# A change to a kernel

A Trainium2 kernel in raw Bass. Each change is traced through the code before it is run; then its result is given, and at the end why.

## The inputs

From the reference program:

~~~python
kernel_name = 'mk_gnn_ffn_d4_gnn_r16_ae2ca6'
~~~

The reference program's inputs, by name, type and shape:

~~~text
x: float32 [3125, 256]
src: int32 [100000]
dst: int32 [100000]
edge_attr_2: float32 [100000, 2]
edge_attr_3: float32 [100000, 3]
edge_weight: float32 [100000]
L0_gnn_W: float32 [256, 256]
L0_gnn_b: float32 [256]
L0_gnn_W1: float32 [256, 256]
L0_gnn_b1: float32 [256]
L0_gnn_W2: float32 [256, 256]
L0_gnn_b2: float32 [256]
L0_ffn_router_w: float32 [8, 256]
L0_ffn_w1: float32 [8, 256, 256]
L0_ffn_b1: float32 [8, 256]
L0_ffn_w2: float32 [8, 256, 256]
L0_ffn_b2: float32 [8, 256]
L1_gnn_W_forward: float32 [64, 256]
L1_gnn_W_reverse: float32 [64, 256]
L1_gnn_attn_forward: float32 [1, 4, 64]
L1_ffn_Wr: float32 [256, 8]
L1_ffn_br: float32 [8]
L1_ffn_ln_g: float32 [8, 256]
L1_ffn_ln_b: float32 [8, 256]
L1_ffn_W1: float32 [8, 256, 1024]
L1_ffn_b1: float32 [8, 1024]
L1_ffn_W2: float32 [8, 1024, 256]
L1_ffn_b2: float32 [8, 256]
L2_gnn_W: float32 [256, 256]
L2_gnn_a_src: float32 [8, 32]
L2_gnn_a_dst: float32 [8, 32]
L2_gnn_edge_W: float32 [256, 3]
L2_gnn_edge_b: float32 [256]
L2_gnn_bias: float32 [256]
L2_ffn_Wg: float32 [8, 256]
L2_ffn_bg: float32 [8]
L2_ffn_W1: float32 [8, 1024, 256]
L2_ffn_b1: float32 [8, 1024]
L2_ffn_W2: float32 [8, 256, 1024]
L2_ffn_b2: float32 [8, 256]
L3_gnn_W: float32 [3, 256, 256]
L3_gnn_b: float32 [3, 256]
L3_ffn_gate_w: float32 [256, 8]
L3_ffn_gate_b: float32 [8]
L3_ffn_w1: float32 [8, 256, 1024]
L3_ffn_b1: float32 [8, 1024]
L3_ffn_w2: float32 [8, 1024, 256]
L3_ffn_b2: float32 [8, 256]
~~~

## The kernel

This version passes the check below. Parts that the changes do not touch are left out, as marked.

~~~python
import math
from contextlib import ExitStack
import numpy as np
import concourse.bass as bass
from concourse import mybir
F32 = mybir.dt.float32
BF16 = mybir.dt.bfloat16
I32 = mybir.dt.int32
ALU = mybir.AluOpType
ACT = mybir.ActivationFunctionType
AX = mybir.AxisListType
P = 128
N = 3125
D = 256
KD = D // P
NB = -(-N // P)
# ... lines 17 to 26 stand in the diff
HEADS1, F1 = 4, 64
HEADS2, F2 = 8, 32
UN = 5
CT = 5
CH = CT * P
CHUNKS = NB // CT
HALF = CH // 2
BANK = (0, 1, 2, 3, 1)
CAPACITY = max(1, math.ceil(1.25 * N / EXPERTS))
BIG = 1.0e30
# ... lines 37 to 41 left out
RB = {"L1": 304, "L2": 312, "L3": 320}
PARAMS = 328
class Phase:
    def __init__(self, nc, label):
        self.nc, self.label, self.stack, self.sems = nc, label, ExitStack(), []
    def sem(self, name):
        s = self.stack.enter_context(self.nc.semaphore(f"{self.label}_{name}"))
        self.sems.append(s)
        return s
# ... lines 51 to 56 left out
                def _(pool):
                    for s in self.sems:
                        pool.sem_clear(s)
        self.stack.close()
        return False
class Steps:
    def __init__(self, eng, sem):
        self.eng, self.sem, self.base, self.n = eng, sem, 0, 0
    def at(self, base):
        self.base, self.n = base, 0
    def then(self, ins):
        ins.then_inc(self.sem, 1)
        self.n += 1
        self.eng.wait_ge(self.sem, self.base + self.n)
def cols(t, start, count):
    return t[:, bass.ds(start, count)]
def view3(ap, b):
# ... lines 74 to 79 stand in the diff
            (S.ends_d, 1, S.sorted_d, RW, S.raw_d), (S.ends_s, 0, S.sorted_s, 4, S.raw_s))):
        tag = "sd"[which]
        endi = A[:, 0:2 * EC].bitcast(I32)
        bini = A[:, 2 * EC:3 * EC].bitcast(I32)
        binf = A[:, 3 * EC:4 * EC]
        ones = A[:, 4 * EC:5 * EC]
        mask = A[:, 5 * EC:6 * EC]
        cum = A[:, 6 * EC:7 * EC]
        prod = A[:, 7 * EC:8 * EC]
        slot = H[:, 0:EC]
        sloti = H[:, EC:2 * EC].bitcast(I32)
# ... lines 91 to 102 left out
        rec = S.CW[:, 0:EC * width]
        rec3 = view3(rec, width)
        pad = S.T[:, 0:NT * width // 2]
        with Phase(nc, f"rank{tag}") as ph:
            s_load, s_pad, s_fill = ph.sem("edges_loaded"), ph.sem("pad_record_made"), ph.sem("pads_stored")
            s_dve, s_tot, s_cum = ph.sem("vector_step"), ph.sem("totals_ready"), ph.sem("prefix_ready")
            s_iota = ph.sem("tile_numbers")
            with nc.Block() as block:
# ... lines 111 to 121 left out
                def _(pool):
                    pool.iota(tiln.bitcast(I32), [[1, NT]], base=0, channel_multiplier=0).then_inc(s_iota, 1)
                @block.vector
                def _(dve):
# ... lines 126 to 189 left out
                    st.at(third + NB - 1)
                    st.then(dve.tensor_copy(ends, tilf[0:1, :]))
                @block.tensor
                def _(pe):
# ... lines 194 to 231 stand in the diff
        with nc.Block() as block:
            @block.sync
            def _(sp):
                sp.dma_start(S.rec_d, S.sorted_d[0:P * NT, :].rearrange("(p t) w -> p (t w)", p=P)).then_inc(s_load, 16)
                sp.dma_start(S.rec_s, S.sorted_s[0:P * NT, :].rearrange("(p t) w -> p (t w)", p=P)).then_inc(s_load, 16)
                sp.wait_ge(s_load, 32)
def degrees(nc, S):
    rec = view3(S.rec_s, 4)
# ... lines 240 to 242 left out
    with Phase(nc, "degree") as ph:
        s_tile, s_hot, s_mm, s_dve = (ph.sem(n) for n in ("tiles_spread", "one_hots_made", "tiles_multiplied", "vector_step"))
        s_row, s_deg, s_root = ph.sem("tile_row_ready"), ph.sem("degrees_ready"), ph.sem("roots_ready")
        with nc.Block() as block:
# ... lines 247 to 278 left out
            def _(act):
                act.wait_ge(s_deg, 1)
                act.activation(S.dinv, S.dinv, ACT.Sqrt).then_inc(s_root, 1)
                act.activation(S.out_norm, S.out_norm, ACT.Sqrt).then_inc(s_root, 1)
            @block.tensor
            def _(pe):
                pe.sem_inc(s_mm, 4)
# ... lines 286 to 289 left out
                def tile(b, t, start, stop):
                    pe.wait_ge(s_hot, t + 1)
                    pe.matmul(S.ps[:, 2, 0:2 * NB], row[:, b, :], hit[:, b, :],
                              start=start, stop=stop).then_inc(s_mm, 1)
                for b in range(4):
                    tile(b, b, b == 0, False)
                with pe.Fori(1, NT // 4 - 1) as i:
                    for b in range(4):
# ... lines 298 to 314 stand in the diff
    with nc.Block() as block:
        @block.vector
        def _(dve):
            dve.memset(S.A, 0.0)
def aggregate(nc, S, label, rec, width, ends, weighted):
    clear_accumulator(nc, S)
    G = S.T[:, 0:U * D].rearrange("p (b n) -> p b n", b=U)
    IB = S.T[:, U * D:U * D + U].bitcast(I32)
    hot = S.T[:, U * D + U:U * D + U + 4 * P].rearrange("p (b n) -> p b n", b=4)
# ... lines 324 to 339 stand in the diff
                def add(i, b):
                    t = i * U + b
                    dve.wait_ge(s_mm, t + U + 1)
                    n = dve.value_load(ends[0:1, bass.ds(t, 1)], min_val=0, max_val=NB - 1)
                    a = S.A[:, bass.ds(n * AW, D)]
# ... lines 345 to 358 stand in the diff
                with pe.Fori(0, LOOPS) as i:
                    for b in range(U):
                        pe.wait_ge(s_rows[b], gathered + i * 16 + 16)
                        pe.wait_ge(s_hot, i * U + b + 1)
# ... lines 363 to 395 stand in the diff
    allmax = S.T[:, 5 * NT + 4:5 * NT + 8]
    neg = S.T[:, 5 * NT + 8:5 * NT + 12]
    with Phase(nc, "l1softmax") as ph:
        s_dve, s_top, s_all, s_neg, s_exp = (ph.sem(n) for n in ("vector_step", "partition_maxima", "maxima", "negated", "exponentials"))
        with nc.Block() as block:
            @block.vector
            def _(dve):
# ... lines 403 to 408 left out
                dve.tensor_reduce(top, C3[:, :, 0:4].rearrange("p t n -> p n t"), AX.X, ALU.max).then_inc(s_top, 1)
# ... lines 410 to 414 left out
            def _(pool):
                pool.wait_ge(s_top, 1)
                pool.partition_all_reduce(allmax, top, P, S.RMAX).then_inc(s_all, 1)
            @block.scalar
            def _(act):
                act.wait_ge(s_neg, 1)
                for h in range(HEADS1):
                    act.activation(C3[:, :, h:h + 1], C3[:, :, h:h + 1], ACT.Exp, bias=neg[:, h:h + 1]).then_inc(s_exp, 1)
# ... lines 423 to 467 stand in the diff
                                      spread(m[:, b % 4, :].unsqueeze(1), [P, HEADS1, F1]),
                                      spread(p, [P, HEADS1, F1]), ALU.mult).then_inc(s_ready, 1)
                def add(i, b):
                    t = i * U + b
                    dve.wait_ge(s_mm, t + U + 1)
                    n = dve.value_load(S.ends_d[0:1, bass.ds(t, 1)], min_val=0, max_val=NB - 1)
                    a = S.A[:, bass.ds(n * AW, AW)]
# ... lines 475 to 488 stand in the diff
                with pe.Fori(0, LOOPS) as i:
# ... lines 490 to 531 stand in the diff
            "logits_T", "logits_T_copied", "logits_spread", "tile_maxima", "logits_stored"))
# ... lines 533 to 544 stand in the diff
                dve.memset(negb, -BIG).then_inc(s_c, 1)
                dve.tensor_copy(idb, S.ident).then_inc(s_c, 1)
                dve.tensor_copy(sel, spread(S.ident[0:8, 0:8].unsqueeze(2), [8, 8, P])).then_inc(s_c, 1)
                dve.wait_ge(s_c, 4)
                def one_hot(i, b):
                    dve.tensor_scalar(hot[:, b % 2, :], S.iota, word(rec, RW, i * U + b, 1), None,
                                      ALU.is_equal).then_inc(s_hot, 1)
                def logits(i, b):
                    t, j = i * U + b, b % 2
                    dve.wait_ge(s_dst, t + 1)
                    dve.wait_ge(s_relu, t + 1)
                    dve.tensor_tensor(prod[:, j, :], ps[:, 2 + j, 0:D], enc[:, j, :], ALU.mult).then_inc(s_prod, 1)
                    dve.wait_ge(s_prod, t + 1)
                    dve.tensor_reduce(dots[:, j, :], prod[:, j, :].rearrange("p (h f) -> p h f", h=HEADS2),
                                      AX.X, ALU.add).then_inc(s_dots, 1)
                    dve.wait_ge(s_dots, t + 1)
                    dve.wait_ge(s_rows[b], gathered + i * 16 + 16)
                    dve.tensor_tensor(dots[:, j, :], dots[:, j, :], G[:, b, :], ALU.add).then_inc(s_sum, 1)
                    dve.wait_ge(s_sum, t + 1)
                    dve.wait_ge(s_store, t + 1)
                    dve.tensor_tensor(al[:, j, :], dots[:, j, :], ps[:, 2 + j, D:AW], ALU.add).then_inc(s_al, 1)
                def maxima(i, b):
                    t, j = i * U + b, b % 2
                    dve.wait_ge(s_spread, t + 1)
                    dve.tensor_reduce(tm[:, j, :], ps[:, 4 + 2 * j:6 + 2 * j, :].rearrange("p k (h n) -> p (k h) n", h=4),
# ... lines 570 to 580 stand in the diff
                pe.wait_ge(s_w, 16)
# ... lines 582 to 624 stand in the diff
                    act.wait_ge(s_enc, t + 1)
                    act.activation(enc[:, j, :], ps[:, j, 2 * P:2 * P + D], ACT.Relu).then_inc(s_relu, 1)
# ... lines 627 to 636 stand in the diff
            @block.vector
            def _(dve):
                st = Steps(dve, s_dve)
                tmp = S.T[:, 0:NT * 4]
                for part in (C[:, 0:NT * 4], C[:, NT * 4:NT * 8], M):
                    v = tmp[:, 0:part.shape[-1]]
                    st.then(dve.tensor_scalar(v, part, 0.2, None, ALU.mult))
                    st.then(dve.tensor_tensor(part, part, v, ALU.max))
def attend_nodes(nc, S):
# ... lines 646 to 667 stand in the diff
                    dve.wait_ge(s_m, t + 1)
                    dve.tensor_tensor(z[:, j, :], cols(C, t * 8, 8), ps[:, 2 + j, 0:8],
                                      ALU.subtract).then_inc(s_z, 1)
                def weigh(i, b):
                    t, j = i * U + b, b % 2
                    dve.wait_ge(s_ex, t + 1)
                    dve.wait_ge(s_rows[b], gathered + i * 16 + 16)
# ... lines 675 to 678 left out
                def add(i, b):
                    t = i * U + b
                    dve.wait_ge(s_mm, t + U + 1)
                    n = dve.value_load(S.ends_d[0:1, bass.ds(t, 1)], min_val=0, max_val=NB - 1)
                    a = S.A[:, bass.ds(n * AW, AW)]
# ... lines 684 to 698 stand in the diff
                    n = pe.value_load(S.ends_d[0:1, bass.ds(t, 1)], min_val=0, max_val=NB - 1)
                    pe.matmul(ps[:, 2 + j, 0:8], hotT[:, j, :], cols(M, n * 8, 8),
                              start=True, stop=True).then_inc(s_m, 1)
# ... lines 702 to 712 stand in the diff
                    t, j = i * U + b, b % 2
                    act.wait_ge(s_tr, t + 1)
                    act.copy(hotT[:, j, :], ps[:, j, 0:P]).then_inc(s_hotT, 1)
                def exps(i, b):
# ... lines 717 to 724 stand in the diff
    tmp, tmp2 = S.T[:, 200:200 + NB], S.T[:, 240:240 + NB]
    with Phase(nc, label) as ph:
        s_stat, s_dve, s_var, s_root = (ph.sem(n) for n in ("tile_stats", "vector_step", "variances", "roots"))
        with nc.Block() as block:
            @block.vector
            def _(dve):
                with dve.Fori(0, NB) as t:
                    dve.bn_stats(cols(stats, t * 6, 6), cols(S.X, t * D, D)).then_inc(s_stat, 1)
# ... lines 733 to 742 left out
                dve.tensor_scalar(tmp2, tmp, EPS, None, ALU.add).then_inc(s_var, 1)
# ... lines 744 to 752 left out
            def _(act):
                for n in range(1 + again):
                    act.wait_ge(s_var, n + 1)
                    act.activation(S.inv2, tmp2, ACT.Sqrt).then_inc(s_root, 1)
def project(nc, S, label, scratch, prepare, prepare_steps, width, weights, finish, finish_steps,
            stores=(), keep=None, loads=(), out_width=AW):
    take = buffers(scratch)
    rows, rowsT, out = take(UN, D), take(UN, D), take(UN, out_width)
    ps = S.ps
# ... lines 762 to 765 left out
        s_rows, s_tr, s_rowsT, s_prod, s_out, s_fin, s_prep = (ph.sem(n) for n in (
            "rows_ready", "transposed", "transposed_copied", "multiplied", "finished", "finish_step", "prepare_step"))
# ... lines 768 to 851 left out
def moe_prepare(nc, S, layer, residual=False):
# ... lines 853 to 855 left out
    bias = S.PRM[:, RB[layer]:RB[layer] + EXPERTS] if layer in RB else None
# ... lines 857 to 876 left out
    take = buffers(S.H)
# ... lines 878 to 884 left out
        s_dve, s_exp, s_in, s_chosen, s_count = (ph.sem(x) for x in ("vector_step", "exponentials", "shifted", "chosen", "counts"))
# ... lines 886 to 945 left out
            def _(act):
                act.wait_ge(s_in, 1) if layer in ("L0", "L1", "L2", "L3") else None
                if layer == "L2":
                    act.activation(v2, v2, ACT.Exp).then_inc(s_exp, 1)
                else:
                    act.activation(prob, work, ACT.Exp).then_inc(s_exp, 1)
            @block.tensor
            def _(pe):
                if layer == "L3":
                    pe.wait_ge(s_chosen, 1)
                    pe.matmul(S.ps[:, 0, 0:n], S.before, first, start=True, stop=True)
                    pe.matmul(S.ps[:, 1, 0:n], S.ones, first, start=True, stop=True).then_inc(s_count, 1)
def experts(nc, S, layer, hidden, func, w1, w2, b2, target):
    MT = hidden // P
# ... lines 960 to 967 left out
    ps = S.ps
    per_expert = CHUNKS * CT
    with Phase(nc, f"{layer}experts") as ph:
        s_w = [ph.sem(f"weights_{q}") for q in range(2)]
        s_x, s_h, s_hT, s_y, s_yb, s_add = (ph.sem(x) for x in ("scaled_tokens", "hidden", "hidden_T", "outputs", "biased", "added"))
        with nc.Block() as block:
# ... lines 974 to 1028 left out
            def _(dve):
                dve.sem_inc(s_yb, 2)
                dve.sem_inc(s_add, 1)
                with dve.Fori(0, EXPERTS // 2) as pair:
                    for q in range(2):
                        def scale(c):
                            for k in range(KD):
                                col = (pair * 2 + q) * KD + k
                                last = dve.tensor_scalar(xe[:, k, :], x3[:, k, bass.ds(c * CH, CH)],
# ... lines 1038 to 1056 left out
def build(nc, a, out):
# ... lines 1058 to 1060 left out
    S.sorted_d = dram("edges_by_destination", (P * NT + EC, RW))
    S.sorted_s = dram("edges_by_source", (P * NT + EC, 4))
    S.rows256 = dram("node_rows_256", (NP, D))
    S.rows128 = dram("node_rows_128", (NP, P))
    S.rows8 = dram("node_rows_8", (NP, 8))
    S.in_ends, S.raw_d, S.raw_s, S.in_edge_w = a["ends"], a["records_d"], a["records_s"], a["edge_w"]
    with ExitStack() as ctx:
        def sb(name, width, dtype=F32, parts=P):
            return ctx.enter_context(nc.sbuf_tensor(name, [parts, width], dtype))[:, :]
        S.X, S.H, S.T = sb("X", NB * D), sb("H", NB * AW), sb("T", KD * NP)
# ... lines 1071 to 1076 stand in the diff
        (S.mean, S.rstd, S.rstd2, S.inv2, S.dinv, S.out_deg, S.out_norm, S.in_norm, S.both) = (
# ... lines 1078 to 1085 stand in the diff
    ownf = S.A[:, P + 1:P + 2]
    with Phase(nc, "start") as ph:
        s_load, s_iota, s_dve = ph.sem("loaded"), ph.sem("numbers"), ph.sem("vector_step")
        with nc.Block() as block:
            @block.sync
            def _(sp):
                sp.dma_start(S.X, a["x"]).then_inc(s_load, 16)
                sp.dma_start(S.PRM, a["params"]).then_inc(s_load, 16)
                sp.wait_ge(s_load, 32)
            @block.gpsimd
            def _(pool):
                pool.iota(numbers, [[1, P]], base=0, channel_multiplier=0).then_inc(s_iota, 1)
                pool.iota(own, [[0, 1]], base=0, channel_multiplier=1).then_inc(s_iota, 1)
# ... lines 1099 to 1139 left out
        s_load, s_mm, s_dve = ph.sem("loaded"), ph.sem("folded"), ph.sem("copied")
        with nc.Block() as block:
            @block.sync
            def _(sp):
                for dst, src in loads:
                    sp.dma_start(dst, src).then_inc(s_load, 16)
                sp.wait_ge(s_load, 16 * len(loads))
# ... lines 1147 to 1157 left out
            def _(dve):
                dve.wait_ge(s_mm, 1)
                first = min(at for _, _, at in pairs)
                dve.tensor_copy(W[:, :, first:width], S.ps[:, 0:KD, first:width]).then_inc(s_dve, 1)
                dve.wait_ge(s_dve, 1)
def second_graph(nc, S, a):
    layer_stats(nc, S, "L1gstats")
    width = P + 2 * HEADS1
# ... lines 1166 to 1179 left out
        s_dve, s_count, s_root = ph.sem("vector_step"), ph.sem("counts"), ph.sem("roots")
        with nc.Block() as block:
            @block.scalar
            def _(act):
                act.wait_ge(s_count, 1)
                act.activation(S.in_norm, S.in_norm, ACT.Sqrt).then_inc(s_root, 1)
            @block.vector
            def _(dve):
                st = Steps(dve, s_dve)
                count = view3(S.A, AW)[:, :, D + HEADS1:D + HEADS1 + 1].rearrange("p t a -> p (t a)")
                dve.tensor_scalar(S.in_norm, count, 1.0, None, ALU.max).then_inc(s_count, 1)
                dve.wait_ge(s_root, 1)
                st.then(dve.reciprocal(S.in_norm, S.in_norm))
def normalise_heads(nc, S, label, heads, guard, bias=None):
# ... lines 1194 to 1197 left out
        s_dve, s_load = ph.sem("vector_step"), ph.sem("bias_loaded")
        with nc.Block() as block:
            @block.sync
            def _(sp):
                if bias is not None:
                    sp.dma_start(brow, bias).then_inc(s_load, 16)
                    sp.wait_ge(s_load, 16)
# ... lines 1205 to 1222 left out
    width = D + 2 * HEADS2
    W = S.A[:, 4000:4000 + KD * width].rearrange("p (k n) -> p k n", k=KD)
    Wn = S.A[:, 4600:4600 + KD * D].rearrange("p (k n) -> p k n", k=KD)
    att = S.A[:, 5200:5200 + KD * 2 * HEADS2].rearrange("p (k n) -> p k n", k=KD)
# ... lines 1227 to 1240 left out
        s_dve, s_rows, s_store = ph.sem("vector_step"), ph.sem("rows"), ph.sem("stored")
        with nc.Block() as block:
            @block.vector
            def _(dve):
                Steps(dve, s_dve).then(dve.tensor_tensor(S.both, S.rstd, S.out_norm, ALU.mult))
                with dve.Fori(0, NB) as t:
                    dve.tensor_scalar(cols(S.H, t * D, D), cols(S.X, t * D, D), cols(S.mean, t, 1), cols(S.both, t, 1),
                                      ALU.subtract, ALU.mult).then_inc(s_rows, 1)
            @block.sync
            def _(sp):
                sp.wait_ge(s_rows, NB)
                sp.dma_start(S.rows256.rearrange("(t p) n -> p t n", p=P), view3(S.H[:, 0:NB * D], D)).then_inc(s_store, 16)
                sp.wait_ge(s_store, 16)
# ... lines 1254 to 1262 left out
        last = hop == 2
# ... lines 1264 to 1270 left out
        s_dve, s_out = ph.sem("vector_step"), ph.sem("stored")
        s_done = ph.sem("nodes_ready")
# ... lines 1273 to 1314 left out
def layout(v):
# ... lines 1316 to 1337 left out
    a["L1_W"] = np.concatenate([f32("L1_gnn_W_forward"), f32("L1_gnn_W_reverse")])
    a["L1_WT"], a["L1_attn"] = a["L1_W"].T, f32("L1_gnn_attn_forward")[0].T
    a["L2_W"], a["L2_WT"] = f32("L2_gnn_W"), f32("L2_gnn_W").T
    att = np.zeros((HEADS2, F2, 2, HEADS2), np.float32)
# ... lines 1342 to 1348 stand in the diff
        if n == 2:
            w1, w2 = w1.transpose(0, 2, 1), w2.transpose(0, 2, 1)
        a[f"L{n}_w1"], a[f"L{n}_w2"] = w1.reshape(EXPERTS * D, -1), w2.reshape(-1, D)
# ... lines 1352 to 1362 left out
~~~

## The check

Each version is built for the chip and then run in the instruction-level simulator with its race detector on. The run must end, and the outputs must be finite and agree with the reference within bounds. A version can fail by a data race, a semaphore race, a deadlock, NaN or inf, wrong values, a read of memory that it has not written, or a refusal by the build. The simulator fills memory that was never written with NaN and refuses most reads of bytes that still belong to an earlier tile.

## Change 1, to the kernel above

~~~diff
--- before.py
+++ after.py
@@ -17,10 +17,11 @@
 NP = NB * P
 E = 100000
 EC = -(-E // P)
-U = 8
+U = 16
 NT = -(-((E + NB * (P - 1)) // P) // U) * U
 LOOPS = NT // U
-GROUP = U // 2
+GROUP = 4
+UP = 8
 RW = 8
 AW = D + 8
 EXPERTS = 8
@@ -74,6 +75,9 @@
     return ap.rearrange("p (a b) -> p a b", b=b)
 def spread(ap, shape):
     return ap.to_broadcast(shape)
+def settle(pool, sem, count, S, scrap):
+    pool.wait_ge(sem, count)
+    pool.tensor_tensor(scrap, S.ones[:, 0:1], S.ones[:, 0:1], ALU.mult)
 def sort_edges(nc, S):
     A, H = S.A, S.H
     for which, (ends, key, table, width, load) in enumerate((
@@ -194,38 +198,41 @@
                     pe.wait_ge(s_tot, NB)
                     pe.matmul(S.ps[:, 0, 0:NB], S.before, tot, start=True, stop=True)
                     pe.matmul(S.ps[:, 1, 0:NB], S.ones, tot, start=True, stop=True).then_inc(s_cum, 1)
-        full = EC // U * U
+        full = EC // UP * UP
         with Phase(nc, f"place{tag}") as ph:
             s_out, so_far = S.records_stored, list(S.stored_so_far)
-            stage = S.T[:, 0:U * width]
-            slots = S.T[:, U * RW:U * RW + U].bitcast(I32)
+            s_staged, s_dve = ph.sem("records_staged"), ph.sem("scrap_ready")
+            stage = S.T[:, 0:UP * width]
+            slots = S.T[:, UP * RW:UP * RW + UP].bitcast(I32)
+            scrap = S.T[:, 100:101]
             with nc.Block() as block:
                 @block.gpsimd
                 def _(pool):
-                    def group(k, g, n, sent):
+                    def group(k, g, n, sent, staged):
                         if sent is not None:
                             for b in range(g * GROUP, g * GROUP + n):
                                 pool.wait_ge(s_out[b], so_far[b] + sent)
                         pool.tensor_copy(stage[:, g * GROUP * width:(g * GROUP + n) * width],
-                                         cols(rec, k * width, n * width))
-                        pool.tensor_copy(slots[:, g * GROUP:g * GROUP + n], cols(sloti, k, n))
-                        pool.drain()
+                                         cols(rec, k * width, n * width)).then_inc(s_staged, 1)
+                        pool.tensor_copy(slots[:, g * GROUP:g * GROUP + n], cols(sloti, k, n)).then_inc(s_staged, 1)
+                        settle(pool, s_staged, staged, S, scrap)
                         for b in range(g * GROUP, g * GROUP + n):
                             pool.indirect_dma_start(
                                 table, bass.IndirectOffsetOnAxis(ap=slots[:, b:b + 1], axis=0),
                                 stage[:, b * width:(b + 1) * width], None).then_inc(s_out[b], 16)
-                    for g in range(2):
-                        group(g * GROUP, g, GROUP, None)
-                    with pool.Fori(1, EC // U) as i:
-                        for g in range(2):
-                            group(i * U + g * GROUP, g, GROUP, i * 16)
+                    groups = UP // GROUP
+                    for g in range(groups):
+                        group(g * GROUP, g, GROUP, None, 2 * (g + 1))
+                    with pool.Fori(1, EC // UP) as i:
+                        for g in range(groups):
+                            group(i * UP + g * GROUP, g, GROUP, i * 16, (i * groups + g + 1) * 2)
                     rest = EC - full
-                    for g in range(2):
+                    for g in range(groups):
                         n = min(GROUP, rest - g * GROUP)
                         if n > 0:
-                            group(full + g * GROUP, g, n, EC // U * 16)
-                    for b in range(U):
-                        S.stored_so_far[b] += (EC // U + (b < rest)) * 16
+                            group(full + g * GROUP, g, n, EC // UP * 16, (EC // UP * groups + g + 1) * 2)
+                    for b in range(UP):
+                        S.stored_so_far[b] += (EC // UP + (b < rest)) * 16
                         pool.wait_ge(s_out[b], S.stored_so_far[b])
     with Phase(nc, "records") as ph:
         s_load = ph.sem("sorted_loaded")
@@ -298,17 +305,43 @@
                         tile(b, i * 4 + b, False, False)
                 for b in range(4):
                     tile(b, NT - 4 + b, False, b == 3)
-def gather(pool, rec, width, table, G, IB, s_rows, s_used):
+def gather(pool, S, rec, width, table, G, IB, s_rows, s_used, s_index):
     rec3 = view3(rec, width)
+    groups = U // GROUP
     with pool.Fori(0, LOOPS) as i:
-        for g in range(2):
+        for g in range(groups):
             pool.wait_ge(s_used, i * U + (g + 1) * GROUP)
             pool.tensor_copy(IB[:, g * GROUP:(g + 1) * GROUP].unsqueeze(2),
-                             rec3[:, bass.ds(i * U + g * GROUP, GROUP), 0:1])
-            pool.drain()
+                             rec3[:, bass.ds(i * U + g * GROUP, GROUP), 0:1]).then_inc(s_index, 1)
+            settle(pool, s_index, i * groups + g + 1, S, S.scrap)
             for b in range(g * GROUP, (g + 1) * GROUP):
                 pool.indirect_dma_start(G[:, b, :], None, table,
                                         bass.IndirectOffsetOnAxis(ap=IB[:, b:b + 1], axis=0)).then_inc(s_rows[b], 16)
+def pipeline(eng, *stages):
+    stages = sorted(stages, key=lambda s: -s[0])
+    for b in range(U):
+        for lag, stage in stages:
+            if b >= lag:
+                stage(0, b - lag)
+    with eng.Fori(1, LOOPS) as i:
+        for b in range(U):
+            for lag, stage in stages:
+                stage(i if b >= lag else i - 1, (b - lag) % U)
+    for b in range(stages[0][0]):
+        for lag, stage in stages:
+            if b < lag:
+                stage(LOOPS - 1, U + b - lag)
+def buffers(region):
+    at = [0]
+    def take(count, width, dtype=F32):
+        words = count * width * (2 if dtype == BF16 else 4) // 4
+        v = region[:, at[0]:at[0] + words]
+        at[0] += words
+        assert at[0] <= region.shape[-1]
+        if dtype != F32:
+            v = v.bitcast(dtype)
+        return v.rearrange("p (b n) -> p b n", b=count)
+    return take
 def word(rec, width, t, w, n=1):
     return view3(rec, width)[:, bass.ds(t, 1), w:w + n].rearrange("p a b -> p (a b)")
 def clear_accumulator(nc, S):
@@ -324,16 +357,16 @@
     with Phase(nc, label) as ph:
         s_rows, gathered = S.rows_gathered, S.gathered
         S.gathered += LOOPS * 16
+        s_index = ph.sem("indices_copied")
         s_hot, s_mm, s_acc = ph.sem("one_hot"), ph.sem("tiles_multiplied"), ph.sem("tiles_added")
         with nc.Block() as block:
             @block.gpsimd
             def _(pool):
-                gather(pool, rec, width, S.rows256, G, IB, s_rows, s_mm)
+                gather(pool, S, rec, width, S.rows256, G, IB, s_rows, s_mm, s_index)
             @block.vector
             def _(dve):
                 def one_hot(i, b):
                     t = i * U + b
-                    dve.wait_ge(s_mm, t + U - 3)
                     dve.tensor_scalar(hot[:, b % 4, :], S.iota, word(rec, width, t, 1),
                                       word(rec, width, t, 2) if weighted else None,
                                       ALU.is_equal, *([ALU.mult] if weighted else [])).then_inc(s_hot, 1)
@@ -345,14 +378,7 @@
                     dve.wait_ge(s_acc, t + 1)
                     dve.tensor_tensor(a, a, S.ps[:, b % 4, 0:D], ALU.add).then_inc(s_acc, 1)
                 dve.sem_inc(s_acc, 1)
-                with dve.Fori(0, LOOPS) as i:
-                    one_hot(i, 0)
-                    one_hot(i, 1)
-                    for b in range(2, U):
-                        one_hot(i, b)
-                        add(i, b - 2)
-                    add(i, U - 2)
-                    add(i, U - 1)
+                pipeline(dve, (0, one_hot), (3, add))
             @block.tensor
             def _(pe):
                 pe.sem_inc(s_mm, U)
@@ -363,33 +389,35 @@
                         pe.matmul(S.ps[:, b % 4, 0:D], hot[:, b % 4, :], G[:, b, :],
                                   start=True, stop=True).then_inc(s_mm, 1)
 def score_edges(nc, S):
-    G = S.T[:, 0:U * 8].rearrange("p (b n) -> p b n", b=U)
-    IB = S.T[:, 2 * U * 8:2 * U * 8 + U].bitcast(I32)
-    tmp = S.T[:, 256:256 + 2 * 32].rearrange("p (k b n) -> p k b n", k=2, b=U)
+    take = buffers(S.T)
+    G, IB = take(U, 8), take(1, U)[:, 0, :].bitcast(I32)
+    half = U // 2
+    tmp = [take(half, 4) for _ in range(4)]
     C3 = view3(S.C, 8)
     rec = view3(S.rec_d, RW)
     with Phase(nc, "l1score") as ph:
         s_rows, gathered = S.rows_gathered, S.gathered
         S.gathered += LOOPS * 16
+        s_index = ph.sem("indices_copied")
         s_done, s_dve = ph.sem("tiles_scored"), ph.sem("vector_step")
         with nc.Block() as block:
             @block.gpsimd
             def _(pool):
                 pool.sem_inc(s_done, U)
-                gather(pool, S.rec_d, RW, S.rows8, G, IB, s_rows, s_done)
-            @block.vector
-            def _(dve):
-                st = Steps(dve, s_dve)
+                gather(pool, S, S.rec_d, RW, S.rows8, G, IB, s_rows, s_done, s_index)
+            @block.vector
+            def _(dve):
                 with dve.Fori(0, LOOPS) as i:
-                    st.at(i)
-                    for b in range(U):
-                        dve.wait_ge(s_rows[b], gathered + i * 16 + 16)
-                    dve.wait_ge(s_done, i * U + U)
-                    d0 = rec[:, bass.ds(i * U, U), 2:3]
-                    d1 = rec[:, bass.ds(i * U, U), 3:4]
-                    dve.tensor_tensor(tmp[:, 0], G[:, 0:U, 0:4], spread(d0, [P, U, 4]), ALU.mult)
-                    st.then(dve.tensor_tensor(tmp[:, 1], G[:, 0:U, 4:8], spread(d1, [P, U, 4]), ALU.mult))
-                    dve.tensor_tensor(C3[:, bass.ds(i * U, U), 0:4], tmp[:, 0], tmp[:, 1], ALU.add).then_inc(s_done, U)
+                    for h in range(2):
+                        for b in range(h * half, (h + 1) * half):
+                            dve.wait_ge(s_rows[b], gathered + i * 16 + 16)
+                        at, fwd, rev = i * U + h * half, tmp[2 * h], tmp[2 * h + 1]
+                        d0, d1 = rec[:, bass.ds(at, half), 2:3], rec[:, bass.ds(at, half), 3:4]
+                        dve.tensor_tensor(fwd, G[:, h * half:(h + 1) * half, 0:4], spread(d0, [P, half, 4]), ALU.mult)
+                        dve.tensor_tensor(rev, G[:, h * half:(h + 1) * half, 4:8], spread(d1, [P, half, 4]),
+                                          ALU.mult).then_inc(s_dve, 1)
+                        dve.wait_ge(s_dve, i * 2 + h + 1)
+                        dve.tensor_tensor(C3[:, bass.ds(at, half), 0:4], fwd, rev, ALU.add).then_inc(s_done, half)
     pen = S.T[:, 0:NT]
     lk = S.T[:, NT:NT + NT * 4].rearrange("p (t n) -> p t n", n=4)
     top = S.T[:, 5 * NT:5 * NT + 4]
@@ -423,45 +451,40 @@
                 act.wait_ge(s_exp, HEADS1)
 def attend_edges(nc, S):
     clear_accumulator(nc, S)
-    G = S.T[:, 0:U * P].rearrange("p (b n) -> p b n", b=U)
-    o = U * P
-    IB = S.T[:, o:o + U].bitcast(I32)
-    o += U
-    hot = S.T[:, o:o + 4 * P].rearrange("p (b n) -> p b n", b=4)
-    o += 4 * P
-    m0 = S.T[:, o:o + 4 * F1].rearrange("p (b n) -> p b n", b=4)
-    o += 4 * F1
-    m = S.T[:, o:o + 4 * F1].rearrange("p (b n) -> p b n", b=4)
-    o += 4 * F1
-    R = S.T[:, o:o + 4 * D].rearrange("p (b n) -> p b n", b=4)
+    take = buffers(S.T)
+    G, IB = take(U, P), take(1, U)[:, 0, :].bitcast(I32)
+    hot, m0, m, R = take(8, P), take(8, F1), take(4, F1), take(4, D)
     rec, C3 = S.rec_d, view3(S.C, 8)
     with Phase(nc, "l1attend") as ph:
         s_rows, gathered = S.rows_gathered, S.gathered
         S.gathered += LOOPS * 16
+        s_index = ph.sem("indices_copied")
         s_fwd, s_msg, s_ready, s_mm, s_acc = (ph.sem(n) for n in (
             "forward_scaled", "message", "rows_weighted", "tiles_multiplied", "tiles_added"))
         with nc.Block() as block:
             @block.gpsimd
             def _(pool):
-                gather(pool, rec, RW, S.rows128, G, IB, s_rows, s_mm)
+                gather(pool, S, rec, RW, S.rows128, G, IB, s_rows, s_mm, s_index)
             @block.scalar
             def _(act):
                 with act.Fori(0, LOOPS) as i:
                     for b in range(U):
                         t = i * U + b
                         act.wait_ge(s_rows[b], gathered + i * 16 + 16)
-                        act.wait_ge(s_mm, t + U - 3)
-                        act.activation(m0[:, b % 4, :], G[:, b, 0:F1], ACT.Copy,
+                        act.wait_ge(s_mm, t + U - 7)
+                        act.activation(m0[:, b % 8, :], G[:, b, 0:F1], ACT.Copy,
                                        scale=word(rec, RW, t, 2)).then_inc(s_fwd, 1)
             @block.vector
             def _(dve):
+                def one_hot(i, b):
+                    dve.tensor_scalar(hot[:, b % 8, :], S.iota, word(rec, RW, i * U + b, 1), None, ALU.is_equal)
+                def message(i, b):
+                    t = i * U + b
+                    dve.wait_ge(s_fwd, t + 1)
+                    dve.scalar_tensor_tensor(m[:, b % 4, :], G[:, b, F1:2 * F1], word(rec, RW, t, 3), m0[:, b % 8, :],
+                                             ALU.mult, ALU.add).then_inc(s_msg, 1)
                 def weigh(i, b):
                     t = i * U + b
-                    dve.wait_ge(s_mm, t + U - 3)
-                    dve.tensor_scalar(hot[:, b % 4, :], S.iota, word(rec, RW, t, 1), None, ALU.is_equal)
-                    dve.wait_ge(s_fwd, t + 1)
-                    dve.scalar_tensor_tensor(m[:, b % 4, :], G[:, b, F1:2 * F1], word(rec, RW, t, 3), m0[:, b % 4, :],
-                                             ALU.mult, ALU.add).then_inc(s_msg, 1)
                     dve.wait_ge(s_msg, t + 1)
                     p = C3[:, bass.ds(t, 1), 0:4].rearrange("p a h -> p (a h)").unsqueeze(2)
                     dve.tensor_tensor(R[:, b % 4, :].rearrange("p (h f) -> p h f", h=HEADS1),
@@ -475,14 +498,7 @@
                     dve.wait_ge(s_acc, t + 1)
                     dve.tensor_tensor(a, a, S.ps[:, b % 4, 0:AW], ALU.add).then_inc(s_acc, 1)
                 dve.sem_inc(s_acc, 1)
-                with dve.Fori(0, LOOPS) as i:
-                    weigh(i, 0)
-                    weigh(i, 1)
-                    for b in range(2, U):
-                        weigh(i, b)
-                        add(i, b - 2)
-                    add(i, U - 2)
-                    add(i, U - 1)
+                pipeline(dve, (0, one_hot), (1, message), (2, weigh), (5, add))
             @block.tensor
             def _(pe):
                 pe.sem_inc(s_mm, U)
@@ -490,42 +506,26 @@
                     for b in range(U):
                         t = i * U + b
                         pe.wait_ge(s_ready, t + 1)
-                        pe.matmul(S.ps[:, b % 4, 0:D], hot[:, b % 4, :], R[:, b % 4, :], start=True, stop=True)
-                        pe.matmul(S.ps[:, b % 4, D:AW], hot[:, b % 4, :],
+                        pe.matmul(S.ps[:, b % 4, 0:D], hot[:, b % 8, :], R[:, b % 4, :], start=True, stop=True)
+                        pe.matmul(S.ps[:, b % 4, D:AW], hot[:, b % 8, :],
                                   cols(S.C, t * 8, 8), start=True, stop=True).then_inc(s_mm, 1)
-def skewed(i, *stages):
-    for x in range(U + len(stages) - 1):
-        for lag, stage in reversed(list(enumerate(stages))):
-            if 0 <= x - lag < U:
-                stage(i, x - lag)
-def buffers(region):
-    at = [0]
-    def take(count, width, dtype=F32):
-        words = count * width * (2 if dtype == BF16 else 4) // 4
-        v = region[:, at[0]:at[0] + words]
-        at[0] += words
-        assert at[0] <= region.shape[-1]
-        if dtype != F32:
-            v = v.bitcast(dtype)
-        return v.rearrange("p (b n) -> p b n", b=count)
-    return take
 def edge_logits(nc, S):
     take = buffers(S.T)
     G, IB = take(U, 8), take(1, U)[:, 0, :].bitcast(I32)
     hot, hotT, enc, prod = take(2, P), take(2, P), take(2, D), take(2, D)
-    att, attT, dots, al, tm = take(2, 4), take(2, P), take(2, 8), take(2, 8), take(2, 8)
-    alT, pen = take(2, P, BF16), take(4, P, BF16)
+    att, attT, dots, al, tm = take(2, 4 * GROUP), take(2, P), take(2, 8), take(2, 8), take(2, 8)
+    alT, pen = take(2, P, BF16), take(8, P, BF16)
     sel = take(8, P, BF16)[0:8]
     idb = take(1, P, BF16)[:, 0, :]
-    EW = take(1, D)[0:4, 0, :]
+    EW = take(GROUP, D)[0:4 * GROUP]
     negb = take(1, 2)[:, 0, 0:1]
     rec, C, M, ps = S.rec_d, S.C, S.M, S.ps
     with Phase(nc, "l2logits") as ph:
         s_rows, gathered = S.rows_gathered, S.gathered
         S.gathered += LOOPS * 16
+        s_index = ph.sem("indices_copied")
         s_c, s_w, s_used = ph.sem("constants"), ph.sem("edge_weights"), ph.sem("maxima")
-        s_hot, s_att, s_tr, s_hotT, s_attT, s_pen = (ph.sem(n) for n in (
-            "one_hot", "attributes", "transposed", "one_hot_T", "attributes_T", "push_down"))
+        s_hot, s_att, s_tr, s_hotT = (ph.sem(n) for n in ("one_hot", "attributes", "transposed", "one_hot_T"))
         s_dst, s_enc, s_relu = (ph.sem(n) for n in ("dst_rows", "encoded", "encoded_relu"))
         s_prod, s_dots, s_sum, s_al = (ph.sem(n) for n in ("product", "dots", "dots_and_src", "logits"))
         s_alT, s_alTs, s_spread, s_tm, s_store = (ph.sem(n) for n in (
@@ -533,12 +533,12 @@
         with nc.Block() as block:
             @block.sync
             def _(sp):
-                sp.dma_start(EW, S.in_edge_w).then_inc(s_w, 16)
+                sp.dma_start(EW.rearrange("p b n -> p (b n)"), S.in_edge_w).then_inc(s_w, 16)
                 sp.wait_ge(s_w, 16)
             @block.gpsimd
             def _(pool):
                 pool.sem_inc(s_used, U)
-                gather(pool, rec, RW, S.rows8, G, IB, s_rows, s_used)
+                gather(pool, S, rec, RW, S.rows8, G, IB, s_rows, s_used, s_index)
             @block.vector
             def _(dve):
                 dve.memset(M, -BIG).then_inc(s_c, 1)
@@ -570,11 +570,11 @@
                                       AX.X, ALU.max).then_inc(s_tm, 1)
                     n = dve.value_load(S.ends_d[0:1, bass.ds(t, 1)], min_val=0, max_val=NB - 1)
                     v = cols(M, n * 8, 8)
-                    dve.wait_ge(s_tm, t + 1)
+                    dve.wait_ge(s_tm, t + 3)
                     dve.wait_ge(s_used, t + U)
                     dve.tensor_tensor(v, v, tm[:, j, :], ALU.max).then_inc(s_used, 1)
-                with dve.Fori(0, LOOPS) as i:
-                    skewed(i, one_hot, logits, maxima)
+                dve.sem_inc(s_tm, 2)
+                pipeline(dve, (0, one_hot), (3, logits), (6, maxima))
             @block.tensor
             def _(pe):
                 pe.wait_ge(s_c, 4)
@@ -582,43 +582,49 @@
                 def transposes(i, b):
                     t, j = i * U + b, b % 2
                     pe.wait_ge(s_hot, t + 1)
-                    pe.transpose(ps[:, j, 0:P], hot[:, j, :], S.ident)
-                    pe.wait_ge(s_att, t + 1)
-                    pe.transpose(ps[0:4, j, P:2 * P], att[:, j, :], S.ident).then_inc(s_tr, 1)
+                    last = pe.transpose(ps[:, j, 0:P], hot[:, j, :], S.ident)
+                    if b % GROUP == 0:
+                        pe.wait_ge(s_att, i * (U // GROUP) + b // GROUP + 1)
+                        last = pe.transpose(ps[0:4 * GROUP, j, P:2 * P], att[:, b // GROUP % 2, :], S.ident)
+                    last.then_inc(s_tr, 1)
                 def rows(i, b):
                     t, j = i * U + b, b % 2
-                    pe.wait_ge(s_attT, t + 1)
                     pe.wait_ge(s_hotT, t + 1)
-                    pe.matmul(ps[:, j, 2 * P:2 * P + D], attT[0:4, j, :], EW, start=True, stop=True).then_inc(s_enc, 1)
+                    pe.matmul(ps[:, j, 2 * P:2 * P + D], attT[0:4 * GROUP, b // GROUP % 2, :], EW[:, b % GROUP, :],
+                              start=True, stop=True).then_inc(s_enc, 1)
                     n = pe.value_load(S.ends_d[0:1, bass.ds(t, 1)], min_val=0, max_val=NB - 1)
                     pe.matmul(ps[:, 2 + j, 0:AW], hotT[:, j, :], S.H[:, bass.ds(n * AW, AW)],
                               start=True, stop=True).then_inc(s_dst, 1)
+                def turn_logits(i, b):
+                    t, j = i * U + b, b % 2
+                    pe.wait_ge(s_al, t + 1)
+                    pe.wait_ge(s_tm, t + 1)
+                    pe.transpose(ps[0:8, 4 + 2 * j, 0:P], al[:, j, :], S.ident).then_inc(s_alT, 1)
                 def spread_logits(i, b):
                     t, j = i * U + b, b % 2
-                    pe.wait_ge(s_al, t + 1)
-                    pe.wait_ge(s_pen, t + 1)
+                    pe.wait_ge(s_alTs, t + 1)
                     for k in range(2):
-                        pe.matmul(ps[:, 4 + 2 * j + k, :], idb, spread(pen[:, b % 4, :].unsqueeze(1), [P, 4, P]),
+                        pe.matmul(ps[:, 4 + 2 * j + k, :], idb, spread(pen[:, b % 8, :].unsqueeze(1), [P, 4, P]),
                                   start=True, stop=False)
-                    pe.transpose(ps[0:8, 2 + j, 3 * P:4 * P], al[:, j, :], S.ident).then_inc(s_alT, 1)
-                    pe.wait_ge(s_alTs, t + 1)
                     for h in range(HEADS2):
                         last = pe.matmul(ps[:, 4 + 2 * j + h // 4, (h % 4) * P:(h % 4 + 1) * P], sel[:, h, :],
                                          alT[0:8, j, :], start=False, stop=(h % 4 == 3))
                     last.then_inc(s_spread, 1)
-                with pe.Fori(0, LOOPS) as i:
-                    skewed(i, transposes, rows, spread_logits)
+                pipeline(pe, (1, transposes), (2, rows), (4, turn_logits), (5, spread_logits))
             @block.scalar
             def _(act):
                 act.sem_inc(s_store, 2)
                 act.wait_ge(s_c, 4)
+                def attributes(i, b):
+                    if b % GROUP == 0:
+                        act.copy(att[:, b // GROUP % 2, :].rearrange("p (b w) -> p b w", b=GROUP),
+                                 view3(rec, RW)[:, bass.ds(i * U + b, GROUP), 4:8]).then_inc(s_att, 1)
                 def copies(i, b):
                     t, j = i * U + b, b % 2
-                    act.copy(att[:, j, :], word(rec, RW, t, 4, 4)).then_inc(s_att, 1)
                     act.wait_ge(s_tr, t + 1)
-                    act.copy(attT[0:4, j, :], ps[0:4, j, P:2 * P]).then_inc(s_attT, 1)
-                    act.activation(pen[:, b % 4, :], ps[:, j, 0:P], ACT.Identity,
-                                   bias=negb, scale=BIG).then_inc(s_pen, 1)
+                    if b % GROUP == 0:
+                        act.copy(attT[0:4 * GROUP, b // GROUP % 2, :], ps[0:4 * GROUP, j, P:2 * P])
+                    act.activation(pen[:, b % 8, :], ps[:, j, 0:P], ACT.Identity, bias=negb, scale=BIG)
                     act.copy(hotT[:, j, :], ps[:, j, 0:P]).then_inc(s_hotT, 1)
                 def relu(i, b):
                     t, j = i * U + b, b % 2
@@ -627,10 +633,9 @@
                 def store(i, b):
                     t, j = i * U + b, b % 2
                     act.wait_ge(s_alT, t + 1)
-                    act.copy(alT[0:8, j, :], ps[0:8, 2 + j, 3 * P:4 * P]).then_inc(s_alTs, 1)
+                    act.copy(alT[0:8, j, :], ps[0:8, 4 + 2 * j, 0:P]).then_inc(s_alTs, 1)
                     act.copy(cols(C, t * 8, 8), al[:, j, :]).then_inc(s_store, 1)
-                with act.Fori(0, LOOPS) as i:
-                    skewed(i, copies, relu, store)
+                pipeline(act, (0, attributes), (1, copies), (2, relu), (4, store))
     with Phase(nc, "l2leaky") as ph:
         s_dve = ph.sem("vector_step")
         with nc.Block() as block:
@@ -646,22 +651,23 @@
     clear_accumulator(nc, S)
     take = buffers(S.T)
     G, IB = take(U, D), take(1, U)[:, 0, :].bitcast(I32)
-    hot, hotT, z, ex, R = take(4, P), take(2, P), take(2, 8), take(4, 8), take(2, D)
+    hot, hotT, z, ex, R = take(8, P), take(2, P), take(2, 8), take(4, 8), take(2, D)
     rec, C, M, ps = S.rec_d, S.C, S.M, S.ps
     with Phase(nc, "l2attend") as ph:
         s_rows, gathered = S.rows_gathered, S.gathered
         S.gathered += LOOPS * 16
+        s_index = ph.sem("indices_copied")
         s_hot, s_tr, s_hotT, s_m, s_z, s_ex, s_R, s_mm, s_acc = (ph.sem(n) for n in (
             "one_hot", "transposed", "one_hot_T", "maxima", "shifted", "exponentials", "rows_weighted",
             "tiles_multiplied", "tiles_added"))
         with nc.Block() as block:
             @block.gpsimd
             def _(pool):
-                gather(pool, rec, RW, S.rows256, G, IB, s_rows, s_mm)
+                gather(pool, S, rec, RW, S.rows256, G, IB, s_rows, s_mm, s_index)
             @block.vector
             def _(dve):
                 def one_hot(i, b):
-                    dve.tensor_scalar(hot[:, b % 4, :], S.iota, word(rec, RW, i * U + b, 1), None,
+                    dve.tensor_scalar(hot[:, b % 8, :], S.iota, word(rec, RW, i * U + b, 1), None,
                                       ALU.is_equal).then_inc(s_hot, 1)
                 def shift(i, b):
                     t, j = i * U + b, b % 2
@@ -684,15 +690,14 @@
                     dve.wait_ge(s_acc, t + 1)
                     dve.tensor_tensor(a, a, ps[:, 4 + b % 4, 0:AW], ALU.add).then_inc(s_acc, 1)
                 dve.sem_inc(s_acc, 1)
-                with dve.Fori(0, LOOPS) as i:
-                    skewed(i, one_hot, shift, weigh, add)
+                pipeline(dve, (0, one_hot), (3, shift), (4, weigh), (6, add))
             @block.tensor
             def _(pe):
                 pe.sem_inc(s_mm, U)
                 def transposes(i, b):
                     t, j = i * U + b, b % 2
                     pe.wait_ge(s_hot, t + 1)
-                    pe.transpose(ps[:, j, 0:P], hot[:, b % 4, :], S.ident).then_inc(s_tr, 1)
+                    pe.transpose(ps[:, j, 0:P], hot[:, b % 8, :], S.ident).then_inc(s_tr, 1)
                 def maxima(i, b):
                     t, j = i * U + b, b % 2
                     pe.wait_ge(s_hotT, t + 1)
@@ -702,11 +707,10 @@
                 def products(i, b):
                     t, j = i * U + b, b % 2
                     pe.wait_ge(s_R, t + 1)
-                    pe.matmul(ps[:, 4 + b % 4, 0:D], hot[:, b % 4, :], R[:, j, :], start=True, stop=True)
-                    pe.matmul(ps[:, 4 + b % 4, D:AW], hot[:, b % 4, :], ex[:, b % 4, :],
+                    pe.matmul(ps[:, 4 + b % 4, 0:D], hot[:, b % 8, :], R[:, j, :], start=True, stop=True)
+                    pe.matmul(ps[:, 4 + b % 4, D:AW], hot[:, b % 8, :], ex[:, b % 4, :],
                               start=True, stop=True).then_inc(s_mm, 1)
-                with pe.Fori(0, LOOPS) as i:
-                    skewed(i, transposes, maxima, products)
+                pipeline(pe, (1, transposes), (2, maxima), (5, products))
             @block.scalar
             def _(act):
                 def copies(i, b):
@@ -717,8 +721,7 @@
                     t, j = i * U + b, b % 2
                     act.wait_ge(s_z, t + 1)
                     act.activation(ex[:, b % 4, :], z[:, j, :], ACT.Exp).then_inc(s_ex, 1)
-                with act.Fori(0, LOOPS) as i:
-                    skewed(i, copies, exps)
+                pipeline(act, (1, copies), (3, exps))
 def layer_stats(nc, S, label, again=False):
     stats = S.T[:, 0:NB * 6]
     s3 = view3(stats, 6)
@@ -1071,6 +1074,7 @@
         S.A, S.CW, S.rec_d = sb("A", NB * AW), sb("CW", 8192), sb("rec_d", NT * RW)
         S.rec_s, S.C = S.CW[:, 0:NT * 4], S.CW[:, 0:NT * 8]
         S.ends_d, S.ends_s = sb("ends_d", NT, I32, 1), sb("ends_s", NT, I32, 1)
+        S.scrap = sb("scrap", 1)
         S.PRM, S.M = sb("PRM", PARAMS), sb("M", NB * HEADS2)
         S.iota, S.ident, S.before, S.ones = sb("iota", P), sb("ident", P), sb("before", P), sb("ones", P)
         S.logits, S.comb = sb("logits", NB * EXPERTS), sb("comb", NB * EXPERTS)
@@ -1078,8 +1082,8 @@
             sb(name, NB) for name in ("mean", "rstd", "rstd2", "inv2", "dinv", "out_deg", "out_norm", "in_norm", "both"))
         S.ps = ctx.enter_context(nc.psum_tensor("ps", [P, 8, 512], F32))[:, :, :]
         S.rows_gathered = [ctx.enter_context(nc.semaphore(f"rows_gathered_{b}")) for b in range(U)]
-        S.gathered, S.stored_so_far = 0, [0] * U
-        S.records_stored = [ctx.enter_context(nc.semaphore(f"records_stored_{b}")) for b in range(U)]
+        S.gathered, S.stored_so_far = 0, [0] * UP
+        S.records_stored = [ctx.enter_context(nc.semaphore(f"records_stored_{b}")) for b in range(UP)]
         program(nc, S, a, out)
 def start(nc, S, a):
     numbers, own = S.A[:, 0:P].bitcast(I32), S.A[:, P:P + 1].bitcast(I32)
@@ -1342,7 +1346,10 @@
     for h in range(HEADS2):
         att[h, :, 0, h], att[h, :, 1, h] = f32("L2_gnn_a_dst")[h], f32("L2_gnn_a_src")[h]
     a["L2_att"] = att.reshape(D, 2 * HEADS2)
-    a["edge_w"] = np.concatenate([f32("L2_gnn_edge_W").T, f32("L2_gnn_edge_b")[None]])
+    edge_w = np.zeros((GROUP, 4, GROUP, D), np.float32)
+    for n in range(GROUP):
+        edge_w[n, :3, n], edge_w[n, 3, n] = f32("L2_gnn_edge_W").T, f32("L2_gnn_edge_b")
+    a["edge_w"] = edge_w.reshape(4 * GROUP, GROUP * D)
     a["L3_W"] = f32("L3_gnn_W").reshape(3 * D, D)
     for n in range(4):
         w1, w2 = f32(f"L{n}_ffn_{'W1' if n in (1, 2) else 'w1'}"), f32(f"L{n}_ffn_{'W2' if n in (1, 2) else 'w2'}")
~~~

### Trace

**Step 1, the diff in order.**
- Constants: U 8→16, GROUP stays 4, UP = 8 is new. NT goes 808→816, LOOPS 101→51.
- `settle`: a Pool wait plus a `tensor_tensor` into a scrap column, in place of `drain`.
- Place phase: U→UP; `s_staged` counts, `scrap = S.T[:, 100:101]`.
- `gather`: `s_index`, four groups. `pipeline` is new; `buffers` moves up; `skewed` goes.
- `aggregate`: `one_hot` loses its `s_mm` wait; lags 0 and 3.
- `score_edges`: halves, four tmp buffers, no `s_done` wait on the Vector engine.
- `attend_edges`: hot and m0 have 8 slots; lags 0, 1, 2, 5.
- `edge_logits`: attributes batched by 4, EW block-diagonal, pen 8 slots, `turn_logits` split off, alT moved to bank 4+2j, new lags.
- `attend_nodes`: hot 8 slots, new lags.
- Allocation: `S.scrap`, semaphore counts. Layout: `edge_w` as [16, 1024].

**Step 2, counts and space.** (100000+25·127)//128 = 806, rounded up to 16 gives 816. `S.C` takes 6528 of 8192 words. T holds 6400 words: aggregate takes 4096+16+512 = 4624; attend_edges 4880; attend_nodes 4096+16+1024+256+16+32+512 = 5952. The softmax scratch ends at 5·816+12 = 4092. All fit.

**Step 3, place phase.** EC = 782, EC//UP = 97, full = 776, rest = 6. The prologue waits for 2 and 4. Trip i=1 waits for 6 and 8, trip 96 ends at 388, and the rest groups wait for 390 and 392. Each group makes two increments, so these equal the totals so far. Stage is words 0–63, slots 64–71, scrap 100, so they are disjoint. The copies are complete before the indirect DMAs are issued, by `pool.wait_ge(sem, count)`.

**Step 4, `gather`.** `s_used` starts at 16. Trip 0 waits for 4, 8, 12, 16; trip 1 group 0 waits for 20, meaning tiles 0–3 are consumed. `s_index` waits for i·4+g+1, one increment each. IB reuse is safe because a consumed tile has had its rows arrive.

**Step 5, `aggregate`.** `pipeline` sorts by lag descending, so step x runs `add(x-3)`, then `one_hot(x)`. Does `one_hot(x)` overwrite slot x%4 while tile x-4 is being multiplied? `add(x-4)`, one step earlier, waited on `dve.wait_ge(s_mm, t + U + 1)` for that tile. For PSUM bank t%4, `add(t-3)` waits `s_acc` ≥ t-2, which means `add(t-4)` is complete, before `one_hot(t)` signals the PE. The removed wait is replaced.

**Step 6, `score_edges`.** `s_done` moves 16, 24, 32. Is fwd rewritten before the previous trip's add has read it? The next trip waits for `s_rows[b]`; those gathers were issued only after `s_done` reached 20 or more, which the add of that half supplies. That orders the reuse.

**Step 7, `attend_edges`.** Step x runs add(x-5), weigh(x-2), message(x-1), one_hot(x). Add(x-5) proves tile x-5 multiplied. Hot slot x%8 was tile x-8; m slot of x-1 was tile x-5; R slot of x-2 was tile x-6. All are older or equal. m0 waits for t+U-7, which is tile t-8 done. PSUM reuse: add(t-3) precedes weigh(t) and has waited for add(t-4). No gap.

**Step 8, `edge_logits`, attributes.** att group g overwrites that of g-2; `copies(4g-1)`, earlier in the step, waited `s_tr` ≥ 4g, past that transpose. attT rows are 4n+w, and EW row 4n+w is non-zero only in column block n, so `EW[:, b % GROUP, :]` picks the right tile. attT reuse: `copies(4g)` waits for transposes(4g), which the PE issues after rows(4g-1); the Trainium skill's TensorE page states that matmuls complete in program order. pen slots are covered likewise.

**Step 9, banks 0 and 1.** PE transposes(t) writes bank t%2. Has relu(t-2) finished reading it? rows(t-1) earlier in the PE step waited `s_hotT` ≥ t, and ScalarE ran relu(t-2) before copies(t-1), in FIFO order. Ordered.

**Step 10, hot in `edge_logits`.** The allocation is still `hot, hotT, enc, prod = take(2, P), ...`, and the unchanged writer is `dve.tensor_scalar(hot[:, b % 2, :], ...).then_inc(s_hot, 1)`, with no wait. The call is now `pipeline(dve, (0, one_hot), (3, logits), (6, maxima))`.

Prologue: b=0 runs one_hot(0), b=1 runs one_hot(1), b=2 runs one_hot(2). No other stage runs, since logits needs b ≥ 3. one_hot(2) writes hot[0]. The reader is `pe.transpose(ps[:, j, 0:P], hot[:, j, :], S.ident)` for tile 0, after `pe.wait_ge(s_hot, t + 1)`. Does any Vector wait lie between one_hot(0) and one_hot(2)? The only one before them is `dve.wait_ge(s_c, 4)`, which says nothing about the PE. The PE must further wait for `s_w`, a DMA, before transposes(0). So three one-hots can land first, and tile 0 can be transposed from tile 2's matrix. Nothing orders the pair.

**Step 11, steady state.** Before one_hot(t) stands logits(t-3), which waits `s_dst` ≥ t-2: rows(t-3). In PE step t-1, rows(t-3) comes before transposes(t-2), so rows(t-3) being done does not show that the reader of hot[t%2] is done. `s_relu` covers relu(t-3), ahead of copies(t-2); `s_spread` covers spread_logits(t-6), also earlier in that PE step. No wait reaches transposes(t-2). The old `skewed` order ran logits(t-1) before one_hot(t), which did cover it; the lag of 3 removed that cover and the buffer was not widened.

**Step 12, `attend_nodes`.** Hot has 8 slots there, and add(x-6) proves tile x-6 multiplied before one_hot(x) replaces x-8. R's two slots: add(t-2) precedes weigh(t) in the same step. That phase holds.

**Step 13, weighing.** The earlier phases close on printed lines. The fault in `edge_logits` holds on every schedule as an unordered write against a read of `hot[:, 0, :]`, first at tiles 0 and 2. Wrong scores could follow, but the race detector should meet the unordered pair first. The forecast is a data race in SBUF.

Verdict before the run: it fails with a data race (chance of passing: 4 in 100).

### Result

The version failed with a data race.

~~~text
RaceCondition: Single-core race (core 0)
WRITE(T) without proper synchronization with prior op WRITE(T) which is DVE instruction #9793, but this WRITE is only synchronized with DVE instructions through #9792.
Prior Instruction I-9692 : DVE TensorScalarPtr out=[dt.float32@T_set+144:[[6400, 128], [1, 128]]] in=[dt.float32@iota_set:[[128, 128], [1, 128]], dt.float32@rec_d_set+1:[[6528, 128], [1, 1]]] op0=AluOpType.is_equal reverse0=False op1=AluOpType.bypass reverse1=False apply_transpose=False is_tensor_scalar_addr=False is_scalar_tensor_tensor=False is_tensor_tensor_scan=False negate_second_output=False  update:S[l2logits_one_hot]++1
Current Instruction I-9694 : DVE TensorScalarPtr out=[dt.float32@T_set+144:[[6400, 128], [1, 128]]] in=[dt.float32@iota_set:[[128, 128], [1, 128]], dt.float32@rec_d_set+17:[[6528, 128], [1, 1]]] op0=AluOpType.is_equal reverse0=False op1=AluOpType.bypass reverse1=False apply_transpose=False is_tensor_scalar_addr=False is_scalar_tensor_tensor=False is_tensor_tensor_scan=False negate_second_output=False  update:S[l2logits_one_hot]++1
~~~

## Trying a fix

Step 10 found it. `T_set+144` is `hot[:, 0, :]`, after 128 words of `G` and 16 of `IB`; `rec_d_set+1` and `+17` are tiles 0 and 2. The repair needs a slot count whose old reader the lagged waits cover.

~~~diff
--- before.py
+++ after.py
@@ -513,5 +513,5 @@
     take = buffers(S.T)
     G, IB = take(U, 8), take(1, U)[:, 0, :].bitcast(I32)
-    hot, hotT, enc, prod = take(2, P), take(2, P), take(2, D), take(2, D)
+    hot, hotT, enc, prod = take(4, P), take(2, P), take(2, D), take(2, D)
     att, attT, dots, al, tm = take(2, 4 * GROUP), take(2, P), take(2, 8), take(2, 8), take(2, 8)
     alT, pen = take(2, P, BF16), take(8, P, BF16)
@@ -548,5 +548,5 @@
                 dve.wait_ge(s_c, 4)
                 def one_hot(i, b):
-                    dve.tensor_scalar(hot[:, b % 2, :], S.iota, word(rec, RW, i * U + b, 1), None,
+                    dve.tensor_scalar(hot[:, b % 4, :], S.iota, word(rec, RW, i * U + b, 1), None,
                                       ALU.is_equal).then_inc(s_hot, 1)
                 def logits(i, b):
@@ -583,5 +583,5 @@
                     t, j = i * U + b, b % 2
                     pe.wait_ge(s_hot, t + 1)
-                    last = pe.transpose(ps[:, j, 0:P], hot[:, j, :], S.ident)
+                    last = pe.transpose(ps[:, j, 0:P], hot[:, b % 4, :], S.ident)
                     if b % GROUP == 0:
                         pe.wait_ge(s_att, i * (U // GROUP) + b // GROUP + 1)
~~~

With four slots, `one_hot(t)` replaces tile t-4. `logits(t-3)`, just before it, waits for `rows(t-3)`, which follows `transposes(t-4)` on the PE. The chain also orders the earlier write. The phase takes 4514 of 6400 words, and 16 is divisible by 4. The other two-slot buffers and PSUM banks recount as ordered, in `attend_nodes` too. The remaining risk is a fault in left-out lines or in phases the run never reached. Chance of passing: 86 in 100.

The patched version passed the check.

The pass confirms that the missing cover of `hot` was the fault that stopped the run, and shows no second one behind it in this check; the patched version was not run on a chip. The patch cures the fault: four slots let the waits already in `logits` order each reuse, and no wait was added. It keeps every lag of the change and gives up 256 more words of `S.T`.

## Why change 1 failed

The deciding rule comes from the message: issue order on the Vector engine is not synchronization. A compute engine's overwrite of an SBUF slot needs a wait or an explicit drain that shows the old write complete as well as the old read.

Before the change, `skewed` ran logits(t-1), with its `s_dst` wait, before one_hot(t), and so protected two slots.

A chip can be harmed by the same missing wait: transposes(0) waits only for a count, so it may read tile 2's one-hot. Harm from the write pair alone was not tried.

The trace in hindsight. The forecast of the trace was right. Step 10 decided it: in the prologue no Vector wait separates one_hot(0) from one_hot(2), and `hot` kept two slots.

Steps 10 and 13 weigh the write against the PE's read. The message reports the write-write pair of the same tiles and slot, which the trace did not list. The steady-state read in step 11 stands by the code, but the run stopped before reaching it.

The patched version leaves the order of step 9 as it was, with no wait added there, and passes; so the check accepts the argument from ScalarE's FIFO order. Step 2 never summed `edge_logits`: 4258 words in the failing version and 4514 of 6400 in the patched version.

To carry over. When the lag between a producer and the stage whose waits guard it grows, recount each buffer's slots against both the prologue and the steady loop. Every reuse of an SBUF slot by a compute engine must be ordered by waits or explicit drains, directly or through a chain, after its old write and its old read, on the same engine too.
